# Reworked start-up of the recurrent loop: split load of the last recurrent weight chunk, step-0 candidate gate in its own PSUM bank, earlier third-window input products, first input block loaded from another queue

A Trainium2 kernel in raw Bass, reviewed for correctness before it was run.

## The reference

~~~python
import numpy as np
import jax
import jax.numpy as jnp
def _softmax(x, axis=-1):
    return jax.nn.softmax(x, axis=axis)
def _gelu(x):
    return jax.nn.gelu(x, approximate=True)
def _silu(x):
    return jax.nn.silu(x)
def _sigmoid(x):
    return jax.nn.sigmoid(x)
def _layernorm(x, axis=-1, eps=1e-05):
    m = jnp.mean(x, axis=axis, keepdims=True)
    v = jnp.var(x, axis=axis, keepdims=True)
    return (x - m) / jnp.sqrt(v + eps)
def _scatter_add(tgt, idx, src, axis=0):
    return tgt.at[idx].add(src)
def _segment_sum(src, seg, n):
    return jax.ops.segment_sum(src, seg, n)
kernel_name = 'mk_cond_resid_d2_seqx_r4_ea204d'
def setup_inputs(seed: int=0):
    np.random.seed(seed)
    _w = jnp.asarray
    def _rec_inputs():
        import jax
        import jax.numpy as jnp
        _rk = jax.random.key(seed)
        x = -0.000125 + 0.9999 * jax.random.normal(jax.random.fold_in(_rk, 1), (16, 256, 512), jnp.float32)
        _lenS = 256 - jax.random.randint(jax.random.fold_in(_rk, 7), (16,), 0, max(1, 256 // 4) + 1, jnp.int32)
        _lenS2 = 256 - jax.random.randint(jax.random.fold_in(_rk, 8), (16,), 0, max(1, 256 // 4) + 1, jnp.int32)
        cond_2048 = 0.000782532 + 0.100527 * jax.random.normal(jax.random.fold_in(_rk, 11), (16, 512), jnp.float32)
        return (x, cond_2048)
    x, cond_2048 = _rec_inputs()
    def _L0_cond_setup():
        import jax, jax.numpy as jnp
        import numpy as np
        key = jax.random.key(seed)
        k1, k2 = jax.random.split(key)
        B, T, C, K = (4, 1024, 512, 4)
        x = jax.random.normal(k1, (B, T, C), dtype=jnp.float32)
        w = jax.random.normal(k2, (K, 1, C), dtype=jnp.float32) * 0.1
        return {'x': x, 'w': w}
    _L0_cond_all = _L0_cond_setup()
    _L0_cond_in = {k: v for k, v in _L0_cond_all.items() if k in ()}
    del _L0_cond_all
    def _L1_cond_setup():
        import jax, jax.numpy as jnp
        import numpy as np
        B, T, D = (16, 128, 512)
        key = jax.random.key(seed)
        k0, k1, k2, k3 = jax.random.split(key, 4)
        scale = 1.0 / np.sqrt(D)
        return {'initial_state': jax.random.normal(k0, (B, D), jnp.float32), 'inputs': jax.random.normal(k1, (B, T, D), jnp.float32), 'W_ih': jax.random.normal(k2, (D, 3 * D), jnp.float32) * scale, 'W_hh': jax.random.normal(k3, (D, 3 * D), jnp.float32) * scale, 'b_ih': jnp.zeros((3 * D,), jnp.float32), 'b_hh': jnp.zeros((3 * D,), jnp.float32)}
    _L1_cond_all = _L1_cond_setup()
    _L1_cond_in = {k: v for k, v in _L1_cond_all.items() if k in ('W_ih', 'W_hh', 'b_ih', 'b_hh')}
    del _L1_cond_all
    return {'x': x, 'cond_2048': cond_2048, 'L1_cond_W_ih': _L1_cond_in['W_ih'], 'L1_cond_W_hh': _L1_cond_in['W_hh'], 'L1_cond_b_ih': _L1_cond_in['b_ih'], 'L1_cond_b_hh': _L1_cond_in['b_hh']}
def reference(x, cond_2048, L1_cond_W_ih, L1_cond_W_hh, L1_cond_b_ih, L1_cond_b_hh):
    import jax
    import jax.numpy as jnp
    def _L0_cond_ref(x, w):
        import jax, jax.numpy as jnp
        import numpy as np
        K = w.shape[0]
        C = x.shape[-1]
        y = jax.lax.conv_general_dilated(x, w, window_strides=(1,), padding=[(K - 1, 0)], dimension_numbers=('NHC', 'HIO', 'NHC'), feature_group_count=C)
        return y
    def _L1_cond_ref(initial_state, inputs, W_ih, W_hh, b_ih, b_hh):
        import jax, jax.numpy as jnp
        import numpy as np
        B, T, D = (16, 128, 512)
        def cell(h, x):
            gi = x @ W_ih + b_ih
            gh = h @ W_hh + b_hh
            i_r, i_z, i_n = jnp.split(gi, 3, axis=-1)
            h_r, h_z, h_n = jnp.split(gh, 3, axis=-1)
            r = jax.nn.sigmoid(i_r + h_r)
            z = jax.nn.sigmoid(i_z + h_z)
            n = jnp.tanh(i_n + r * h_n)
            h_new = (1.0 - z) * n + z * h
            return (h_new, h_new)
        xs = jnp.swapaxes(inputs, 0, 1)
        _, hs = jax.lax.scan(cell, initial_state, xs)
        return jnp.swapaxes(hs, 0, 1)
    x = x + _L0_cond_ref(x, cond_2048[:, None, :])
    x = x + _L1_cond_ref(cond_2048, x, L1_cond_W_ih, L1_cond_W_hh, L1_cond_b_ih, L1_cond_b_hh)
    return x
_drawn_inputs = setup_inputs
def setup_inputs(seed=0):
    import zlib
    import numpy as np
    out = dict(_drawn_inputs(seed))
    spreads = {'L1_cond_b_ih': (0.0, 0.1), 'L1_cond_b_hh': (0.0, 0.1)}
    factors = {}
    for name, (base, spread) in spreads.items():
        noise = np.random.default_rng([zlib.crc32(name.encode()), seed]).standard_normal(out[name].shape)
        drawn = base * np.exp(spread * noise) if base else spread * noise
        out[name] = jnp.asarray(drawn.astype(out[name].dtype))
    for name, factor in factors.items():
        out[name] = (out[name] * factor).astype(out[name].dtype)
    return out
~~~

## The kernel before

This version passed the check below.

~~~python
import concourse.bass as bass
from concourse import mybir
from contextlib import ExitStack
F32 = mybir.dt.float32
BF16 = mybir.dt.bfloat16
ALU = mybir.AluOpType
ACT = mybir.ActivationFunctionType
P = 128
J, C, D = 4, 4, 32
B, T, F = 16, 256, 512
K = 16
CB = C * B
H = 2
CH = C // H
HB = CH * B
G = 2 * CH
TB = 16
NB = T // TB
BANDED = range(1, C)
NQ = P // G
W2 = 2 * TB
LONG = [(a, min(a + W2, T)) for a in range(W2 + TB, T, W2)]
KEEP = 144
LAP = K - 1 + W2
QT = 4
NT = TB // QT
TAPS = 3 * K
FEW = 4
WARM = 6
LATE = 18
IDLE = {1: 4, 2: 2}
M2 = T // 2
RZ, IN, END = CH * D, 3 * CH * D, 4 * CH * D
Q = 3
STORES = [(n * TB, (n + 1) * TB) for n in range(NB - 1)] + [(T - 16, T - 8), (T - 8, T - 2), (T - 2, T)]
def build(nc, x, cond, w_ih, w_hh, b_ih, b_hh, out):
    assert J * D == P
    ctx = ExitStack()
    with ctx:
        def sb(name, shape, dt=F32):
            return ctx.enter_context(nc.sbuf_tensor(name, shape, dt))
        def pb(name, n=512):
            return ctx.enter_context(nc.psum_tensor(name, [P, n], F32))
        def sem(name):
            return ctx.enter_context(nc.semaphore(name))
        def halves(name):
            return [sem(f"{name}{f}") for f in range(H)]
        x1 = sb("x1", [P, C, KEEP * B])
        xs = sb("xs", [P, C, TB * B])
        xw = {c: sb(f"xw{c}", [P, NQ, 2, B]) for c in BANDED}
        tz = {c: sb(f"tz{c}", [P, NQ, G * K]) for c in BANDED}
        xb = [sb(f"xb{k}", [P, C, LAP * B]) for k in range(2)]
        cpad = sb("cpad", [P, C, TAPS])
        eye = sb("eye", [P, P])
        wih = sb("wih", [P, C, 3 * C, P])
        whh = sb("whh", [P, C, 4 * F])
        cnd = sb("cnd", [P, C, B])
        bih = sb("bih", [P, 3 * C])
        bhh = sb("bhh", [P, 3 * C])
        bcol = sb("bcol", [P, H, 4, CH])
        bc = sb("bc", [P, H, END])
        pre = sb("pre", [P, B])
        zeros = sb("zeros", [P, 512], BF16)
        gt = sb("gt", [P, H, G, D])
        gn = sb("gn", [P, 2, 2, H, CH, B, 2])
        rz = sb("rz", [P, H, 2, HB, 2])
        an = sb("an", [P, H, HB, 2])
        zcp = sb("zcp", [P, H, 2 * CH, B, 2])
        nzh = sb("nzh", [P, H, 2 * CH, B, 2])
        hp = sb("hp", [P, 2, 2 * C + 1, B, 2])
        pg = [[pb(f"pg{q}{f}") for f in range(H)] for q in range(Q)]
        pcv = [pb(f"pcv{q}") for q in range(2)]
        scratch = nc.dram_tensor("taps", (P, C, TAPS), F32)
        s_cnd = sem("s_cnd")
        s_small = sem("s_small")
        s_xs = sem("s_xs")
        s_wih = [sem(f"s_wih{c}") for c in range(C)]
        s_whh = [sem(f"s_whh{c}") for c in range(C)]
        s_whn = sem("s_whn")
        s_xw = {c: sem(f"s_xw{c}") for c in BANDED}
        s_xe = sem("s_xe")
        s_early = sem("s_early")
        s_xb = [[sem(f"s_xb{k}{c}") for c in range(C)] for k in range(len(LONG))]
        s_scr = sem("s_scr")
        s_tz = {c: sem(f"s_tz{c}") for c in BANDED}
        s_out = [sem(f"s_out{k}") for k in range(len(STORES))]
        s_zero = sem("s_zero")
        s_clear = sem("s_clear")
        s_cp = sem("s_cp")
        s_band = sem("s_band")
        s_bits = sem("s_bits")
        s_bcol = sem("s_bcol")
        s_bc = sem("s_bc")
        s_first = sem("s_first")
        s_eye = sem("s_eye")
        s_dg = sem("s_dg")
        s_c3 = sem("s_c3")
        s_ev = sem("s_ev")
        s_long = sem("s_long")
        s_cv = sem("s_cv")
        s_x1 = sem("s_x1")
        s_seed = halves("s_seed")
        s_gi = halves("s_gi")
        s_tin = halves("s_tin")
        s_gh = halves("s_gh")
        s_trz = halves("s_trz")
        s_tn = halves("s_tn")
        s_rz = halves("s_rz")
        s_zc = halves("s_zc")
        s_zh = halves("s_zh")
        s_an = halves("s_an")
        s_n = halves("s_n")
        s_h = halves("s_h")
        s_o = sem("s_o")
        block = ctx.enter_context(nc.Block())
        def h_of(t, c):
            return hp[:, (t + 1) % 2, 1:, :, 1].rearrange("p (c u) b -> p u c b", u=2)[:, 0, c]
        def diagonal(lag):
            return xb[0][:, :, :].rearrange("p c n -> p (c n)")[:, lag * P:(lag + 1) * P]
        def chunks(a):
            return a.rearrange("p (c b) -> p c b", b=B)
        def x1_of(c, a, b):
            return x1[:, c, a % KEEP * B:(a % KEEP + b - a) * B]
        def window(k):
            return xb[k % 2]
        def share(total, steps, t):
            a, b = steps
            return range(total * min(max(t - a, 0), b - a) // (b - a), total * min(max(t + 1 - a, 0), b - a) // (b - a))
        ROUNDS = {1: 4, 2: 6, 3: 8}
        TURNED = {1: (5, 7), 2: (7, 9), 3: (9, 12)}
        EARLY = (1, 12)
        SPANS = [(a - W2 - 4, a - 4) for a, _ in LONG]
        BAND = {1: 0, 2: 2, 3: 4}
        WINDOWS = {1: (1, 3), 2: (3, 5), 3: (5, 7)}
        PIECES = 4
        FIRST = [(lag, c) for lag in range(FEW) for c in range(C - 1)]
        REST = [(lag, c) for lag in range(K) for c in range(C - 1)]
        EVERY = [(lag, c) for c in range(C) for lag in range(K)]
        def arriving(k, c):
            at = SPANS[k][0] + W2 // C * c
            return (at - 3, at - 1) if k == c == 0 else (at - 6, at - 2)
        @block.sync
        def _(sp):
            def band(c, g):
                if c == BANDED[0] and g == 0:
                    sp.wait_ge(s_scr, 16)
                    sp.wait_ge(s_band, len(BANDED))
                sp.dma_start(tz[c][W2 * g:W2 * (g + 1), :, g * K:(g + 1) * K],
                             bass.AP(scratch, (g * C + c) * TAPS, [[1, W2], [G * C * TAPS, NQ], [1, K]])
                             ).then_inc(s_tz[c], 16)
            def load(c, q):
                i, g = divmod(q, G)
                sp.dma_start(xw[c][W2 * g:W2 * (g + 1), :, i, :],
                             x[:, c, TB * i * B:(TB * i + W2) * B].rearrange("(p e) (w b) -> e w p b", e=G, b=B)[g]
                             ).then_inc(s_xw[c], 16)
            def load_long(k, c, i):
                a, b = LONG[k]
                if i == c == k == 0:
                    sp.wait_ge(s_c3, 1)
                if i == c == 0 and k == 1:
                    sp.wait_ge(s_early, K)
                if i == 0 and k >= 2:
                    sp.wait_ge(s_long, len(EVERY) * (k - 2) + K * (c + 1))
                n = (K - 1 + b - a) * B
                at, to = n * i // PIECES, n * (i + 1) // PIECES
                first = (a - K + 1) * B
                sp.dma_start(window(k)[:, c, at:to], x[:, c, first + at:first + to]).then_inc(s_xb[k][c], 16)
            def store(k, c):
                a, b = STORES[k]
                sp.wait_ge(s_o, b)
                sp.dma_start(out[:, c, a * B:b * B], x1_of(c, a, b)).then_inc(s_out[k], 16)
            sp.dma_start(cnd[:, :, :], cond).then_inc(s_cnd, 16)
            sp.dma_start(xs[:, :, :], x[:, :, 0:TB * B]).then_inc(s_xs, 16)
            for c in range(C):
                sp.dma_start(wih[:, c, :, :], w_ih[:, c, :, :]).then_inc(s_wih[c], 16)
            for c in range(C):
                sp.dma_start(whh[:, c, F:], w_hh[:, c, :]).then_inc(s_whh[c], 16)
            for c in range(C):
                sp.wait_ge(s_whh[c], 16)
            sp.dma_start(xb[1][:, 0, :], x[:, 0, B:(W2 + TB) * B]).then_inc(s_xe, 16)
            for t in range(T):
                sp.wait_ge(s_h[0], t + 1)
                for c in BANDED:
                    if t == BAND[c]:
                        for g in range(G):
                            band(c, g)
                    for q in share(2 * G, WINDOWS[c], t):
                        load(c, q)
                for k in range(len(LONG)):
                    for c in range(C):
                        for i in share(PIECES, arriving(k, c), t):
                            load_long(k, c, i)
                for k, (a, b) in enumerate(STORES[:NB - 1]):
                    for c in share(C, (b, b + C), t):
                        store(k, c)
                for k, (a, b) in enumerate(STORES[NB - 1:-1], NB - 1):
                    if b == t:
                        sp.wait_ge(s_o, b)
                        sp.dma_start(out[:, :, a * B:b * B], x1_of(slice(None), a, b)).then_inc(s_out[k], 16)
            a, b = STORES[-1]
            sp.wait_ge(s_o, b)
            sp.dma_start(out[:, :, a * B:b * B], x1_of(slice(None), a, b)).then_inc(s_out[len(STORES) - 1], 16)
            for k in range(len(STORES)):
                sp.wait_ge(s_out[k], 16 * (C if k < NB - 1 else 1))
        @block.gpsimd
        def _(pool):
            pool.memset(cpad[:, :, :], 0.0).then_inc(s_cp, 1)
            pool.memset(eye[:, :], 1.0).then_inc(s_eye, 1)
            pool.wait_ge(s_eye, 1)
            pool.affine_select(eye[:, :], eye[:, :], [[-1, P]], ALU.is_equal, 0.0, base=0,
                               channel_multiplier=1).then_inc(s_eye, 1)
            pool.wait_ge(s_cnd, 16)
            pool.wait_ge(s_cp, 1)
            pool.tensor_copy(cpad[:, :, K:2 * K], cnd[:, :, :]).then_inc(s_cp, 1)
            pool.wait_ge(s_cp, 2)
            pool.tensor_scalar(cpad[:, :, 2 * K - 1:2 * K], cpad[:, :, 2 * K - 1:2 * K], 1.0, None,
                               ALU.add).then_inc(s_cp, 1)
            pool.memset(an[:, :, :, :], 0.0).then_inc(s_zero, 1)
            pool.memset(rz[:, :, :, :, :], 0.0).then_inc(s_zero, 1)
            pool.memset(zcp[:, :, :, :, :], 0.0).then_inc(s_zero, 1)
            pool.memset(nzh[:, :, :, :, :], 0.0).then_inc(s_zero, 1)
            pool.wait_ge(s_bc, H)
            for c in BANDED:
                pool.memset(tz[c][:, :, :], 0.0).then_inc(s_band, 1)
            def add_out(t):
                for f in range(H):
                    pool.wait_ge(s_h[f], t + 2)
                o = x1_of(slice(None), t, t + 1)
                pool.tensor_tensor(o, o, h_of(t, slice(None)), ALU.add).then_inc(s_o, 1)
            for t in range(T):
                for f in range(H):
                    pool.wait_ge(s_rz[f], t + 1)
                    pool.wait_ge(s_h[f], t + 1)
                    pool.tensor_tensor(nzh[:, f, ::2, :, 1], chunks(rz[:, f, 1, :, 1]),
                                       h_of(t - 1, slice(f * CH, (f + 1) * CH)),
                                       ALU.mult).then_inc(s_zh[f], 1)
                    if f == 0 and t:
                        add_out(t - 1)
            add_out(T - 1)
        @block.tensor
        def _(pe):
            def product(m, f, c):
                if m < 2 and f == 0:
                    pe.wait_ge(s_wih[c], 16)
                if m < 2 and c < C - 1:
                    pe.wait_ge(s_first, len(FIRST))
                if c == 0:
                    pe.wait_ge(s_seed[f], m + 1)
                    if FEW <= 2 * m < TB:
                        pe.wait_ge(s_first, len(FIRST) + len(REST))
                    elif TB <= 2 * m < LONG[0][0]:
                        pe.wait_ge(s_x1, NT * len(BANDED))
                        pe.wait_ge(s_early, K)
                    elif 2 * m >= LONG[0][0]:
                        pe.wait_ge(s_long, len(EVERY) * sum(a <= 2 * m for a, _ in LONG))
                for j in range(J):
                    i = pe.matmul(pg[m % Q][f][D * j:D * (j + 1), RZ:END], x1_of(c, 2 * m, 2 * m + 2),
                                  wih[:, c, :, :].rearrange("p (g k) (j d) -> p j g k d", g=3, j=J)
                                  [:, j, :, f * CH:(f + 1) * CH],
                                  start=False, stop=True, skip_group_check=True)
                if c == C - 1:
                    i.then_inc(s_gi[f], 1)
            def recur(t, f, c):
                for j in range(J):
                    i = pe.matmul(pg[t // 2 % Q][f][D * j:D * (j + 1), 0:IN],
                                  hp[:, t % 2, 2 * c + 1 - t % 2:2 * c + 3 - t % 2, :, 1].rearrange("p u b -> p (u b)"),
                                  whh[:, c, 0:3 * F].rearrange("p (g j f n) -> p j f g n", g=3, j=J, f=H)[:, j, f],
                                  start=False, stop=True, skip_group_check=True)
                return i
            def recur_first(f, c):
                hh = hp[:, 0, 2 * c + 1:2 * c + 3, :, 1].rearrange("p u b -> p (u b)")
                for j in range(J):
                    o = pg[0][f][D * j:D * (j + 1), :]
                    pe.matmul(o[:, RZ:IN], hh,
                              whh[:, c, F:3 * F].rearrange("p (g j f n) -> p j f g n", g=2, j=J, f=H)[:, j, f],
                              start=False, stop=True, skip_group_check=True)
                    i = pe.matmul(o[:, 0:RZ], hh,
                                  whh[:, c, 3 * F:].rearrange("p (j f n) -> p j f n", j=J, f=H)[:, j, f],
                                  start=False, stop=True, skip_group_check=True)
                return i
            def turn(c, r):
                k = c - BANDED[0]
                if r == 0:
                    pe.wait_ge(s_xw[c], 128)
                    pe.wait_ge(s_tz[c], 64)
                    if k >= 2:
                        pe.wait_ge(s_x1, NT * (k - 1))
                for j in range(J):
                    i = pe.matmul(pcv[k % 2][D * j:D * (j + 1), r * G * K:(r + 1) * G * K],
                                  xw[c][:, j * NQ // J + r, :, :].rearrange("p i b -> p (i b)"),
                                  tz[c][:, j * NQ // J + r, :], start=True, stop=True)
                if r == NQ // J - 1:
                    i.then_inc(s_cv, 1)
            def tap(lag, w, begin=False):
                return pe.matmul(pcv[0][:, lag * B:TB * B], w, xs[:, C - 1, 0:(TB - lag) * B],
                                 start=begin, stop=lag == K - 1, skip_group_check=True)
            pe.wait_ge(s_clear, 1)
            for q in range(Q):
                for f in range(H):
                    pe.matmul(pg[q][f][:, :], zeros[:, 0:P], zeros[:, :], start=True, stop=True).then_inc(s_bits, 1)
            for _ in range(WARM):
                pe.matmul(pcv[0][:, :], zeros[:, 0:P], zeros[:, :], start=True, stop=True)
            pe.wait_ge(s_xs, 16)
            pe.wait_ge(s_eye, 2)
            tap(0, eye[:, :], True)
            for lag in range(K):
                pe.wait_ge(s_dg, lag + 1)
                i = tap(lag, diagonal(lag))
            i.then_inc(s_c3, 1)
            for c in range(C):
                if c == C - 1:
                    pe.wait_ge(s_ev, 1)
                for m in range(2):
                    for f in range(H):
                        product(m, f, c)
            pe.wait_ge(s_tin[0], 1)
            pe.wait_ge(s_tin[1], 1)
            for f in range(H):
                pe.wait_ge(s_h[f], 1)
            for c in range(C):
                pe.wait_ge(s_whh[c], 16)
                if c < C - 1:
                    pe.wait_ge(s_whn, c + 1)
                for f in range(H):
                    if c < C - 1:
                        recur(0, f, c)
                    else:
                        recur_first(f, c).then_inc(s_gh[f], 1)
                for _ in range(IDLE.get(c, 0)):
                    pe.matmul(pcv[0][:, :], zeros[:, 0:P], zeros[:, :], start=True, stop=True)
            for c in range(C):
                product(2, 0, c)
            pe.wait_ge(s_whn, C)
            for t in range(1, T):
                m = t // 2
                if t % 2 == 0:
                    pe.wait_ge(s_tin[0], m + 1)
                    pe.wait_ge(s_tin[1], m + 1)
                pe.wait_ge(s_h[0], t + 1)
                recur(t, 0, 0)
                recur(t, 0, 1)
                recur(t, 1, 0)
                pe.wait_ge(s_h[1], t + 1)
                recur(t, 0, 2)
                recur(t, 0, 3).then_inc(s_gh[0], 1)
                recur(t, 1, 1)
                recur(t, 1, 2)
                recur(t, 1, 3).then_inc(s_gh[1], 1)
                for c in range(C):
                    if m + 2 < M2:
                        product(m + 2, t % 2, c)
                    for e, at in ROUNDS.items():
                        for r in range(2 * c, 2 * c + 2):
                            if t == at:
                                turn(e, r)
        @block.scalar
        def _(act):
            def seed(m, f):
                if m < Q:
                    act.wait_ge(s_bits, 2 * Q)
                    act.wait_ge(s_bc, H)
                else:
                    act.wait_ge(s_tn[f], 2 * (m - Q) + 2)
                act.activation(pg[m % Q][f][:, 0:END], bc[:, f, :], ACT.Copy).then_inc(s_seed[f], 1)
            act.dma_start(bih[:, :], b_ih).then_inc(s_small, 16)
            act.dma_start(bhh[:, :], b_hh).then_inc(s_small, 16)
            act.wait_ge(s_cp, 3)
            act.dma_start(scratch[:, :, :], cpad[:, :, :]).then_inc(s_scr, 16)
            act.wait_ge(s_eye, 2)
            act.wait_ge(s_cnd, 16)
            for lag in range(K):
                act.activation(diagonal(lag), eye[:, :], ACT.Copy, scale=cnd[:, C - 1, K - 1 - lag:K - lag]).then_inc(s_dg, 1)
            for m in range(Q):
                for f in range(H):
                    seed(m, f)
            act.wait_ge(s_c3, 1)
            act.activation(x1[:, C - 1, 0:TB * B], pcv[0][:, 0:TB * B], ACT.Copy).then_inc(s_ev, 1)
            act.activation(pre[:, :], cnd[:, 0, :], ACT.Sigmoid)
            for c in range(C):
                act.wait_ge(s_whh[c], 16)
                act.activation(whh[:, c, 0:F], whh[:, c, 3 * F:], ACT.Copy).then_inc(s_whn, 1)
            act.wait_ge(s_zero, 4)
            for t in range(T):
                u = slice(t % 2 * B, (t % 2 + 1) * B)
                for f in range(H):
                    act.wait_ge(s_trz[f], t + 1)
                    act.activation(rz[:, f, :, :, 1].rearrange("p g (c b) -> p (g c) b", b=B), gt[:, f, :, u],
                                   ACT.Sigmoid).then_inc(s_rz[f], 1)
                    act.activation(zcp[:, f, ::2, :, 1], gt[:, f, CH:, u],
                                   ACT.Sigmoid, scale=-1.0).then_inc(s_zc[f], 1)
                    act.wait_ge(s_an[f], t + 1)
                    act.activation(nzh[:, f, ::2, :, 0], chunks(an[:, f, :, 1]), ACT.Tanh).then_inc(s_n[f], 1)
                if t % 2 and t // 2 + Q < M2:
                    for f in range(H):
                        seed(t // 2 + Q, f)
        @block.vector
        def _(dve):
            def first(q):
                lag, c = FIRST[q]
                if lag:
                    dve.wait_ge(s_first, q - (C - 1) + 1)
                a, b = lag, FEW
                o = x1[:, c, a * B:b * B]
                dve.scalar_tensor_tensor(o, xs[:, c, (a - lag) * B:(b - lag) * B], cnd[:, c, K - 1 - lag:K - lag],
                                         o if lag else xs[:, c, a * B:b * B], ALU.mult, ALU.add).then_inc(s_first, 1)
            def rest(q):
                lag, c = REST[q]
                if lag:
                    dve.wait_ge(s_first, len(FIRST) + q - (C - 1) + 1)
                a, b = max(FEW, lag), TB
                o = x1[:, c, a * B:b * B]
                dve.scalar_tensor_tensor(o, xs[:, c, (a - lag) * B:(b - lag) * B], cnd[:, c, K - 1 - lag:K - lag],
                                         o if lag else xs[:, c, a * B:b * B], ALU.mult, ALU.add).then_inc(s_first, 1)
            def long(k, q):
                lag, c = EVERY[q]
                a, b = LONG[k]
                if lag == 0:
                    dve.wait_ge(s_xb[k][c], 16 * PIECES)
                if q == 0 and b > KEEP:
                    for n in range(max(a - KEEP, 0) // TB, (b - 1 - KEEP) // TB + 1):
                        dve.wait_ge(s_out[n], 16 * C)
                if lag:
                    dve.wait_ge(s_long, len(EVERY) * k + q)
                o, xx, n = x1_of(c, a, b), window(k), b - a
                now = xx[:, c, (K - 1) * B:(K - 1 + n) * B]
                dve.scalar_tensor_tensor(o, xx[:, c, (K - 1 - lag) * B:(K - 1 - lag + n) * B],
                                         cnd[:, c, K - 1 - lag:K - lag],
                                         o if lag else now, ALU.mult, ALU.add).then_inc(s_long, 1)
            def early(lag):
                if lag:
                    dve.wait_ge(s_early, lag)
                else:
                    dve.wait_ge(s_xe, 16)
                o, xx, n = x1_of(0, TB, TB + W2), xb[1], W2 * B
                dve.scalar_tensor_tensor(o, xx[:, 0, (K - 1 - lag) * B:(K - 1 - lag) * B + n],
                                         cnd[:, 0, K - 1 - lag:K - lag],
                                         o if lag else xx[:, 0, (K - 1) * B:(K - 1) * B + n],
                                         ALU.mult, ALU.add).then_inc(s_early, 1)
            def spread(c, q):
                k = c - BANDED[0]
                if q == 0:
                    dve.wait_ge(s_cv, k + 1)
                lo, hi = K - 1 - q * QT, K - 1 - q * QT - QT
                cols = pcv[k % 2][:, :].rearrange("p (d s) -> p s d", s=K)[:, lo:(hi if hi >= 0 else None):-1, :]
                o = x1[:, c, TB * B:(TB + W2) * B].rearrange("p (i t b) -> p t i b", i=2, b=B)[:, q * QT:(q + 1) * QT]
                dve.transpose(o, cols).then_inc(s_x1, 1)
            def transpose_in(m, f):
                dve.wait_ge(s_gi[f], m + 1)
                dve.transpose(gn[:, m % 2, :, f, :, :, 1].rearrange("p u c b -> p c u b"),
                              pg[m % Q][f][:, IN:END]).then_inc(s_tin[f], 1)
            def transpose_rz(t, f):
                dve.wait_ge(s_gh[f], t + 1)
                dve.transpose(gt[:, f, :, :].rearrange("p c r -> p (c r)"),
                              pg[t // 2 % Q][f][:, RZ:IN]).then_inc(s_trz[f], 1)
            def transpose_n(t, f):
                dve.transpose(gn[:, t // 2 % 2, :, f, :, :, 0].rearrange("p u c b -> p c u b"),
                              pg[t // 2 % Q][f][:, 0:RZ]).then_inc(s_tn[f], 1)
            def scan_n(t, f):
                dve.wait_ge(s_rz[f], t + 1)
                dve.wait_ge(s_tn[f], t + 1)
                dve.wait_ge(s_tin[f], t // 2 + 1)
                dve.tensor_tensor_scan(an[:, f].rearrange("p n s -> p (n s)"),
                                       rz[:, f, 0].rearrange("p n s -> p (n s)"),
                                       gn[:, t // 2 % 2, t % 2, f].rearrange("p c b s -> p (c b s)"),
                                       0.0, ALU.mult, ALU.add).then_inc(s_an[f], 1)
            def scan_h(t, f):
                dve.wait_ge(s_n[f], t + 1)
                dve.wait_ge(s_zh[f], t + 1)
                dve.wait_ge(s_zc[f], t + 1)
                if t > 1:
                    dve.wait_ge(s_o, t - 1)
                a, n = 2 * f * CH + 1, 2 * CH - 1
                dve.tensor_tensor_scan(hp[:, (t + 1) % 2, a:a + n].rearrange("p c b s -> p (c b s)"),
                                       zcp[:, f, 0:n].rearrange("p c b s -> p (c b s)"),
                                       nzh[:, f, 0:n].rearrange("p c b s -> p (c b s)"),
                                       0.0, ALU.mult, ALU.add).then_inc(s_h[f], 1)
            dve.memset(zeros[:, :], 0.0).then_inc(s_clear, 1)
            dve.memset(hp[:, :, :, :, :], 0.0).then_inc(s_clear, 1)
            dve.wait_ge(s_cnd, 16)
            dve.wait_ge(s_clear, 2)
            for f in range(H):
                dve.tensor_copy(h_of(-1, slice(f * CH, (f + 1) * CH)),
                                cnd[:, f * CH:(f + 1) * CH, :]).then_inc(s_h[f], 1)
            dve.wait_ge(s_small, 32)
            dve.tensor_copy(bcol[:, :, 3, :], bih[:, 2 * C:].rearrange("p (f k) -> p f k", f=H)).then_inc(s_bcol, 1)
            dve.tensor_copy(bcol[:, :, 0, :], bhh[:, 2 * C:].rearrange("p (f k) -> p f k", f=H)).then_inc(s_bcol, 1)
            for g in range(2):
                dve.tensor_tensor(bcol[:, :, 1 + g, :], bih[:, g * C:(g + 1) * C].rearrange("p (f k) -> p f k", f=H),
                                  bhh[:, g * C:(g + 1) * C].rearrange("p (f k) -> p f k", f=H),
                                  ALU.add).then_inc(s_bcol, 1)
            dve.wait_ge(s_bcol, 4)
            for f in range(H):
                dve.transpose(bc[:, f, :].rearrange("p (k d) -> p k d", d=D),
                              bcol[:, f].rearrange("p s k -> p (s k)").unsqueeze(2).to_broadcast([P, 4 * CH, D])
                              ).then_inc(s_bc, 1)
            dve.wait_ge(s_xs, 16)
            for q in range(len(FIRST)):
                first(q)
            for q in range(len(REST) - LATE):
                rest(q)
            dve.wait_ge(s_zero, 4)
            transpose_in(0, 0)
            transpose_in(0, 1)
            for q in range(len(REST) - LATE, len(REST)):
                rest(q)
            for t in range(T):
                transpose_rz(t, 0)
                transpose_n(t, 0)
                scan_n(t, 0)
                transpose_rz(t, 1)
                transpose_n(t, 1)
                scan_h(t, 0)
                scan_n(t, 1)
                if t == 0:
                    transpose_in(1, 0)
                m = (t + 1) // 2 + 1
                if m < M2:
                    transpose_in(m, 1 - t % 2)
                scan_h(t, 1)
                for c, steps in TURNED.items():
                    for q in share(NT, steps, t):
                        spread(c, q)
                for lag in share(K, EARLY, t):
                    early(lag)
                for k, steps in enumerate(SPANS):
                    for q in share(len(EVERY), steps, t):
                        long(k, q)
    return nc
def kernel(x, cond_2048, L1_cond_W_ih, L1_cond_W_hh, L1_cond_b_ih, L1_cond_b_hh):
    import numpy as np
    import concourse.bacc as bacc
    from concourse.bass_utils import run_bass_kernel_spmd
    def rows(a):
        return np.ascontiguousarray(np.asarray(a).reshape(J, C, D, -1).transpose(0, 2, 1, 3).reshape(P, C, -1))
    def bias(b):
        return np.ascontiguousarray(np.asarray(b).reshape(3, J, C, D).transpose(1, 3, 0, 2).reshape(P, 3 * C))
    w_ih = rows(L1_cond_W_ih).reshape(P, C, 3, J, C, D).transpose(0, 1, 2, 4, 3, 5).reshape(P, C, 3 * C, P)
    arrays = {
        "x": rows(np.asarray(x).transpose(2, 1, 0).reshape(F, T * B)),
        "cond": rows(np.asarray(cond_2048).T),
        "w_ih": np.ascontiguousarray(w_ih),
        "w_hh": rows(L1_cond_W_hh),
        "b_ih": bias(L1_cond_b_ih),
        "b_hh": bias(L1_cond_b_hh),
    }
    nc = bacc.Bacc("TRN2", target_bir_lowering=False, num_devices=1)
    args = [nc.dram_tensor(n, a.shape, F32, kind="ExternalInput").ap() for n, a in arrays.items()]
    out = nc.dram_tensor("out", (P, C, T * B), F32, kind="ExternalOutput").ap()
    build(nc, *args, out)
    r = run_bass_kernel_spmd(nc, [arrays], core_ids=[0])
    got = r.results[0]["out"].reshape(J, D, C, T, B).transpose(4, 3, 0, 2, 1)
    return np.ascontiguousarray(got.reshape(B, T, F))
~~~

## The change

The change shortens the path from the weight loads to the first recurrent step. The candidate-gate products of step 0 go into the idle bank `pcv[1]`, seeded with their bias, so step 0 needs none of the ScalarE weight copies, and the reset and update gates can be released before the last third of the last `whh` chunk arrives. The last `whh` chunk therefore comes in two DMAs, with `s_whl` for the second. Part of the input product of window 2 fills TensorE's waiting time, and the `xs` load moves to the ScalarE queue so that it is issued beside the weight loads.

~~~diff
--- before.py
+++ after.py
@@ -27,9 +27,9 @@
 TAPS = 3 * K
 FEW = 4
 WARM = 6
 LATE = 18
-IDLE = {1: 4, 2: 2}
+IDLE = {0: 3, 1: 4}
 M2 = T // 2
 RZ, IN, END = CH * D, 3 * CH * D, 4 * CH * D
 Q = 3
 STORES = [(n * TB, (n + 1) * TB) for n in range(NB - 1)] + [(T - 16, T - 8), (T - 8, T - 2), (T - 2, T)]
@@ -75,8 +75,9 @@
         s_small = sem("s_small")
         s_xs = sem("s_xs")
         s_wih = [sem(f"s_wih{c}") for c in range(C)]
         s_whh = [sem(f"s_whh{c}") for c in range(C)]
+        s_whl = sem("s_whl")
         s_whn = sem("s_whn")
         s_xw = {c: sem(f"s_xw{c}") for c in BANDED}
         s_xe = sem("s_xe")
         s_early = sem("s_early")
@@ -98,11 +99,13 @@
         s_ev = sem("s_ev")
         s_long = sem("s_long")
         s_cv = sem("s_cv")
         s_x1 = sem("s_x1")
+        s_seed_n = sem("s_seed_n")
         s_seed = halves("s_seed")
         s_gi = halves("s_gi")
         s_tin = halves("s_tin")
+        s_gn = sem("s_gn")
         s_gh = halves("s_gh")
         s_trz = halves("s_trz")
         s_tn = halves("s_tn")
         s_rz = halves("s_rz")
@@ -169,15 +172,15 @@
                 a, b = STORES[k]
                 sp.wait_ge(s_o, b)
                 sp.dma_start(out[:, c, a * B:b * B], x1_of(c, a, b)).then_inc(s_out[k], 16)
             sp.dma_start(cnd[:, :, :], cond).then_inc(s_cnd, 16)
-            sp.dma_start(xs[:, :, :], x[:, :, 0:TB * B]).then_inc(s_xs, 16)
             for c in range(C):
                 sp.dma_start(wih[:, c, :, :], w_ih[:, c, :, :]).then_inc(s_wih[c], 16)
-            for c in range(C):
+            for c in range(C - 1):
                 sp.dma_start(whh[:, c, F:], w_hh[:, c, :]).then_inc(s_whh[c], 16)
-            for c in range(C):
-                sp.wait_ge(s_whh[c], 16)
+            sp.dma_start(whh[:, C - 1, F:3 * F], w_hh[:, C - 1, 0:2 * F]).then_inc(s_whh[C - 1], 16)
+            sp.dma_start(whh[:, C - 1, 3 * F:], w_hh[:, C - 1, 2 * F:]).then_inc(s_whl, 16)
+            sp.wait_ge(s_whh[C - 1], 16)
             sp.dma_start(xb[1][:, 0, :], x[:, 0, B:(W2 + TB) * B]).then_inc(s_xe, 16)
             for t in range(T):
                 sp.wait_ge(s_h[0], t + 1)
                 for c in BANDED:
@@ -238,13 +241,15 @@
                         add_out(t - 1)
             add_out(T - 1)
         @block.tensor
         def _(pe):
-            def product(m, f, c):
+            def product(m, f, c, last=C - 1):
                 if m < 2 and f == 0:
                     pe.wait_ge(s_wih[c], 16)
                 if m < 2 and c < C - 1:
                     pe.wait_ge(s_first, len(FIRST))
+                if m == 2 and c == C - 1:
+                    pe.wait_ge(s_seed[f], m + 1)
                 if c == 0:
                     pe.wait_ge(s_seed[f], m + 1)
                     if FEW <= 2 * m < TB:
                         pe.wait_ge(s_first, len(FIRST) + len(REST))
@@ -257,25 +262,28 @@
                     i = pe.matmul(pg[m % Q][f][D * j:D * (j + 1), RZ:END], x1_of(c, 2 * m, 2 * m + 2),
                                   wih[:, c, :, :].rearrange("p (g k) (j d) -> p j g k d", g=3, j=J)
                                   [:, j, :, f * CH:(f + 1) * CH],
                                   start=False, stop=True, skip_group_check=True)
-                if c == C - 1:
+                if c == last:
                     i.then_inc(s_gi[f], 1)
             def recur(t, f, c):
                 for j in range(J):
                     i = pe.matmul(pg[t // 2 % Q][f][D * j:D * (j + 1), 0:IN],
                                   hp[:, t % 2, 2 * c + 1 - t % 2:2 * c + 3 - t % 2, :, 1].rearrange("p u b -> p (u b)"),
                                   whh[:, c, 0:3 * F].rearrange("p (g j f n) -> p j f g n", g=3, j=J, f=H)[:, j, f],
                                   start=False, stop=True, skip_group_check=True)
                 return i
-            def recur_first(f, c):
-                hh = hp[:, 0, 2 * c + 1:2 * c + 3, :, 1].rearrange("p u b -> p (u b)")
+            def recur_rz(f, c):
                 for j in range(J):
-                    o = pg[0][f][D * j:D * (j + 1), :]
-                    pe.matmul(o[:, RZ:IN], hh,
-                              whh[:, c, F:3 * F].rearrange("p (g j f n) -> p j f g n", g=2, j=J, f=H)[:, j, f],
-                              start=False, stop=True, skip_group_check=True)
-                    i = pe.matmul(o[:, 0:RZ], hh,
+                    i = pe.matmul(pg[0][f][D * j:D * (j + 1), RZ:IN],
+                                  hp[:, 0, 2 * c + 1:2 * c + 3, :, 1].rearrange("p u b -> p (u b)"),
+                                  whh[:, c, F:3 * F].rearrange("p (g j f n) -> p j f g n", g=2, j=J, f=H)[:, j, f],
+                                  start=False, stop=True, skip_group_check=True)
+                return i
+            def recur_n(f, c):
+                for j in range(J):
+                    i = pe.matmul(pcv[1][D * j:D * (j + 1), f * RZ:(f + 1) * RZ],
+                                  hp[:, 0, 2 * c + 1:2 * c + 3, :, 1].rearrange("p u b -> p (u b)"),
                                   whh[:, c, 3 * F:].rearrange("p (j f n) -> p j f n", j=J, f=H)[:, j, f],
                                   start=False, stop=True, skip_group_check=True)
                 return i
             def turn(c, r):
@@ -297,8 +305,9 @@
             pe.wait_ge(s_clear, 1)
             for q in range(Q):
                 for f in range(H):
                     pe.matmul(pg[q][f][:, :], zeros[:, 0:P], zeros[:, :], start=True, stop=True).then_inc(s_bits, 1)
+            pe.matmul(pcv[1][:, :], zeros[:, 0:P], zeros[:, :], start=True, stop=True).then_inc(s_bits, 1)
             for _ in range(WARM):
                 pe.matmul(pcv[0][:, :], zeros[:, 0:P], zeros[:, :], start=True, stop=True)
             pe.wait_ge(s_xs, 16)
             pe.wait_ge(s_eye, 2)
@@ -316,21 +325,27 @@
             pe.wait_ge(s_tin[0], 1)
             pe.wait_ge(s_tin[1], 1)
             for f in range(H):
                 pe.wait_ge(s_h[f], 1)
-            for c in range(C):
+            pe.wait_ge(s_seed_n, H)
+            for c in range(C - 1):
                 pe.wait_ge(s_whh[c], 16)
-                if c < C - 1:
-                    pe.wait_ge(s_whn, c + 1)
                 for f in range(H):
-                    if c < C - 1:
-                        recur(0, f, c)
-                    else:
-                        recur_first(f, c).then_inc(s_gh[f], 1)
+                    recur_rz(f, c)
+                    recur_n(f, c)
+                if c < H:
+                    product(2, c, C - 1, C - 2)
                 for _ in range(IDLE.get(c, 0)):
                     pe.matmul(pcv[0][:, :], zeros[:, 0:P], zeros[:, :], start=True, stop=True)
-            for c in range(C):
-                product(2, 0, c)
+            product(2, 0, 0, C - 2)
+            pe.wait_ge(s_whh[C - 1], 16)
+            for f in range(H):
+                recur_rz(f, C - 1).then_inc(s_gh[f], 1)
+            pe.wait_ge(s_whl, 16)
+            recur_n(0, C - 1)
+            recur_n(1, C - 1).then_inc(s_gn, 1)
+            for c in range(1, C - 1):
+                product(2, 0, c, C - 2)
             pe.wait_ge(s_whn, C)
             for t in range(1, T):
                 m = t // 2
                 if t % 2 == 0:
@@ -346,23 +361,24 @@
                 recur(t, 1, 1)
                 recur(t, 1, 2)
                 recur(t, 1, 3).then_inc(s_gh[1], 1)
                 for c in range(C):
-                    if m + 2 < M2:
-                        product(m + 2, t % 2, c)
+                    if m + 2 < M2 and not (t == 1 and c == C - 1):
+                        product(m + 2, t % 2, c, C - 2 if t == 1 else C - 1)
                     for e, at in ROUNDS.items():
                         for r in range(2 * c, 2 * c + 2):
                             if t == at:
                                 turn(e, r)
         @block.scalar
         def _(act):
             def seed(m, f):
                 if m < Q:
-                    act.wait_ge(s_bits, 2 * Q)
+                    act.wait_ge(s_bits, 2 * Q + 1)
                     act.wait_ge(s_bc, H)
                 else:
                     act.wait_ge(s_tn[f], 2 * (m - Q) + 2)
                 act.activation(pg[m % Q][f][:, 0:END], bc[:, f, :], ACT.Copy).then_inc(s_seed[f], 1)
+            act.dma_start(xs[:, :, :], x[:, :, 0:TB * B]).then_inc(s_xs, 16)
             act.dma_start(bih[:, :], b_ih).then_inc(s_small, 16)
             act.dma_start(bhh[:, :], b_hh).then_inc(s_small, 16)
             act.wait_ge(s_cp, 3)
             act.dma_start(scratch[:, :, :], cpad[:, :, :]).then_inc(s_scr, 16)
@@ -372,13 +388,15 @@
                 act.activation(diagonal(lag), eye[:, :], ACT.Copy, scale=cnd[:, C - 1, K - 1 - lag:K - lag]).then_inc(s_dg, 1)
             for m in range(Q):
                 for f in range(H):
                     seed(m, f)
+            for f in range(H):
+                act.activation(pcv[1][:, f * RZ:(f + 1) * RZ], bc[:, f, 0:RZ], ACT.Copy).then_inc(s_seed_n, 1)
             act.wait_ge(s_c3, 1)
             act.activation(x1[:, C - 1, 0:TB * B], pcv[0][:, 0:TB * B], ACT.Copy).then_inc(s_ev, 1)
             act.activation(pre[:, :], cnd[:, 0, :], ACT.Sigmoid)
             for c in range(C):
-                act.wait_ge(s_whh[c], 16)
+                act.wait_ge(s_whh[c] if c < C - 1 else s_whl, 16)
                 act.activation(whh[:, c, 0:F], whh[:, c, 3 * F:], ACT.Copy).then_inc(s_whn, 1)
             act.wait_ge(s_zero, 4)
             for t in range(T):
                 u = slice(t % 2 * B, (t % 2 + 1) * B)
@@ -452,10 +470,13 @@
                 dve.wait_ge(s_gh[f], t + 1)
                 dve.transpose(gt[:, f, :, :].rearrange("p c r -> p (c r)"),
                               pg[t // 2 % Q][f][:, RZ:IN]).then_inc(s_trz[f], 1)
             def transpose_n(t, f):
+                if t == 0:
+                    dve.wait_ge(s_gn, 1)
+                g = pg[t // 2 % Q][f][:, 0:RZ] if t else pcv[1][:, f * RZ:(f + 1) * RZ]
                 dve.transpose(gn[:, t // 2 % 2, :, f, :, :, 0].rearrange("p u c b -> p c u b"),
-                              pg[t // 2 % Q][f][:, 0:RZ]).then_inc(s_tn[f], 1)
+                              g).then_inc(s_tn[f], 1)
             def scan_n(t, f):
                 dve.wait_ge(s_rz[f], t + 1)
                 dve.wait_ge(s_tn[f], t + 1)
                 dve.wait_ge(s_tin[f], t // 2 + 1)
~~~

## The check

The check is the build for the chip, then a run in the instruction-level simulator with its race detector on. The run must end, and the outputs must be finite and agree with the reference within bounds. The ways it can end:

A. it passes
B. a data race: two accesses to the same memory (SBUF, PSUM or DRAM) that nothing orders, a PSUM bank conflict among them
C. a semaphore race: a wait that different increments can meet, or an increment or clear that is not ordered with a wait and can change what the wait sees
D. deadlock or hang: instructions wait on each other for ever, whether the build finds the cycle, the simulator stops, or the run times out
E. NaN or inf turns up in an output or on the way
F. wrong values: finite, but they differ from the reference by more than the check allows
G. a read of memory that was never written or still holds another tile's data, or an access out of bounds
H. the build refuses the kernel: no space, an operand or instruction that the hardware rules do not allow, or a check of the builder such as low-precision accumulation
I. the chip stops the program with an error

## The review, before the run

**`pcv[1]` as a new accumulator (least trusted).** Its uses come in this order:
- The zero matmul with `start=True` sets the written-bits of the whole bank and makes the seventh increment of `s_bits`.
- ScalarE seeds wait for `2 * Q + 1` = 7. Two Copies then write columns 0:64 and 64:128, giving `s_seed_n` = 2.
- TensorE waits `s_seed_n, H` before any `recur_n`. With `start=False` and the bits set, the products add onto the bias; the Trainium skill's PSUM page states that ScalarE writes leave those bits alone.
- No matmul with `start=True` touches this bank in between. `WARM`, the taps and `IDLE` all use `pcv[0]`.
- VectorE reads both column ranges after `s_gn` ≥ 1. That increment sits on the last matmul of `recur_n(1, C - 1)`, after every other `recur_n` in TensorE order.
- The next writer is `turn(2, r)` at t = 6. TensorE has by then waited `s_h[0]` ≥ 7, meaning `scan_h(5, 0)`. Both step-0 transposes come before it, and each `scan_n(0, f)` waits for its `s_tn`.

No two engines share the bank unordered.

**Step-0 values.** `recur_n` uses `whh[:, c, 3 * F:]` with the old (j, f, n) split: 64 columns per half. Rows u = 1 hold bias plus a product with the zeroed gap of `hp`. At t = 1, `transpose_n` reads `pg[0]`, whose u = 1 rows hold the seed plus step 1's products. It overwrites u = 0 of `gn` with bare bias, after `scan_n(0, f)` has used it. The values are correct.

**Split weights.** `whh[:, 3, F:3F]` is covered by `s_whh[3]`, and `whh[:, 3, 3F:]` by `s_whl`. `recur_rz(f, 3)` follows the first wait and `recur_n(·, 3)` the second. ScalarE's copy of chunk 3 waits `s_whl`. From t = 1, `recur` reads 0:3F after `s_whn` ≥ 4 and the earlier `s_whh` waits. The ranges that the DMAs and the copy write are disjoint.

**Window 2 products, bank `pg[2][f]`.** Chunk 3 is now first for each half, and `if m == 2 and c == C - 1` waits `s_seed[f]` ≥ 3. `x1` chunk 3 is complete from `s_ev`, and `wih[3]` was already awaited in `product(0, 0, 3)`. Half 0 gets chunks 3, 0, 1, 2. Half 1 gets 3 early and 0, 1, 2 at t = 1, where `not (t == 1 and c == C - 1)` prevents a double add. `last=C - 2` moves the increment to chunk 2, the final product in each half. `s_gi[f]` therefore still counts 1, 2, 3, and `transpose_in(2, f)` sees all four chunks.

**Deadlock.** `product(2, 0, 0, C - 2)` now precedes the `s_gh` increments and waits `s_first` = 12 + 48 = 60. VectorE reaches 60 before its t loop. On the way, loads and its own earlier work aside, it needs only `s_zero` and `s_gi[f]` ≥ 1, and the latter comes from `product(0, f, 3)`, already issued. ScalarE's seeds need `s_bits` and `s_bc`, both earlier. `s_whn` is no longer needed for step 0. No cycle is left.

**Bank conflicts around `s_gh`.** After `s_gh[0]`, VectorE reads `pg[0][0]` while TensorE writes `pg[0][1]`, `pcv[1]` and `pg[2][0]`, which are other banks. `recur(1, ·)` waits `s_h[0]` ≥ 2, after both `transpose_rz(0, ·)`. `seed(3, f)` still waits `s_tn[f]` ≥ 2, which `transpose_n(1, f)` supplies.

**`IDLE` on `pcv[0]`.** These matmuls follow the `s_ev` wait, so ScalarE has read its result. `turn(1)` comes at t = 4 on the same engine.

**`xs`.** It has one writer, and its readers on TensorE and VectorE still wait `s_xs` ≥ 16.

**Dropped waits on SyncE.** They only paced the `xb[1]` load; nothing had written `xb[1]` before, and `s_xe` still guards it.

**Resources.** There are eight PSUM banks, as before, and about 110 semaphores of the 256 on the core, of which some are reserved. SBUF is unchanged, and operand shapes match the former code.

Chances: A 94%, B 2%, C 0.5%, D 1%, E 0.3%, F 1%, G 0.5%, H 0.5%, I 0.2%.

Forecast: A.

## The result

The version passed the check.

## An earlier try

An earlier version of this change failed with a data race:

~~~text
PsumBankConflict: PSUM bank conflict (core 0): DVE READ(pg00) and the earlier PE WRITE(pg00) both use PSUM bank 0, partitions 0-31, and nothing orders them: the earlier instruction is PE instruction #145 and engine DVE is only synchronized with PE instructions through #140. Two engines may not access one 2048-byte PSUM bank within the same 32-partition quadrant at the same time, reads included and whether or not their bytes overlap (here partitions 0-31 on PE and 0-127 on DVE): the bank is one single-ported RAM per partition and the hardware does not arbitrate. On trn2 the NEFF runs to completion and NRT reports TRAINIUM_NC_ERROR_TYPE_PSUM_COLLISION (NRT_EXEC_COMPLETED_WITH_ERR, code 1004), a colliding read can return corrupted data and a colliding Activation or DVE write is mostly dropped; measured for every pairing of a PE write, an Activation read or write and a DVE read or write in one block, clean across quadrants and across banks. Order the two with a semaphore wait, or put them on different banks. (neuron-cc's scheduler fences such pairs, in a pass concourse does not run; Tile serializes the accesses to each PSUM bank.)
[cut]
~~~

From that version to this one:

~~~diff
--- before.py
+++ after.py
@@ -100,10 +100,11 @@
         s_long = sem("s_long")
         s_cv = sem("s_cv")
         s_x1 = sem("s_x1")
+        s_seed_n = sem("s_seed_n")
         s_seed = halves("s_seed")
         s_gi = halves("s_gi")
         s_tin = halves("s_tin")
-        s_gf = halves("s_gf")
+        s_gn = sem("s_gn")
         s_gh = halves("s_gh")
         s_trz = halves("s_trz")
         s_tn = halves("s_tn")
@@ -280,7 +281,7 @@
                 return i
             def recur_n(f, c):
                 for j in range(J):
-                    i = pe.matmul(pg[0][f][D * j:D * (j + 1), 0:RZ],
+                    i = pe.matmul(pcv[1][D * j:D * (j + 1), f * RZ:(f + 1) * RZ],
                                   hp[:, 0, 2 * c + 1:2 * c + 3, :, 1].rearrange("p u b -> p (u b)"),
                                   whh[:, c, 3 * F:].rearrange("p (j f n) -> p j f n", j=J, f=H)[:, j, f],
                                   start=False, stop=True, skip_group_check=True)
@@ -305,6 +306,7 @@
             for q in range(Q):
                 for f in range(H):
                     pe.matmul(pg[q][f][:, :], zeros[:, 0:P], zeros[:, :], start=True, stop=True).then_inc(s_bits, 1)
+            pe.matmul(pcv[1][:, :], zeros[:, 0:P], zeros[:, :], start=True, stop=True).then_inc(s_bits, 1)
             for _ in range(WARM):
                 pe.matmul(pcv[0][:, :], zeros[:, 0:P], zeros[:, :], start=True, stop=True)
             pe.wait_ge(s_xs, 16)
@@ -324,11 +326,12 @@
             pe.wait_ge(s_tin[1], 1)
             for f in range(H):
                 pe.wait_ge(s_h[f], 1)
+            pe.wait_ge(s_seed_n, H)
             for c in range(C - 1):
                 pe.wait_ge(s_whh[c], 16)
-                pe.wait_ge(s_whn, c + 1)
                 for f in range(H):
-                    recur(0, f, c)
+                    recur_rz(f, c)
+                    recur_n(f, c)
                 if c < H:
                     product(2, c, C - 1, C - 2)
                 for _ in range(IDLE.get(c, 0)):
@@ -336,10 +339,10 @@
             product(2, 0, 0, C - 2)
             pe.wait_ge(s_whh[C - 1], 16)
             for f in range(H):
-                recur_rz(f, C - 1).then_inc(s_gf[f], 1)
+                recur_rz(f, C - 1).then_inc(s_gh[f], 1)
             pe.wait_ge(s_whl, 16)
-            for f in range(H):
-                recur_n(f, C - 1).then_inc(s_gh[f], 1)
+            recur_n(0, C - 1)
+            recur_n(1, C - 1).then_inc(s_gn, 1)
             for c in range(1, C - 1):
                 product(2, 0, c, C - 2)
             pe.wait_ge(s_whn, C)
@@ -369,7 +372,7 @@
         def _(act):
             def seed(m, f):
                 if m < Q:
-                    act.wait_ge(s_bits, 2 * Q)
+                    act.wait_ge(s_bits, 2 * Q + 1)
                     act.wait_ge(s_bc, H)
                 else:
                     act.wait_ge(s_tn[f], 2 * (m - Q) + 2)
@@ -386,6 +389,8 @@
             for m in range(Q):
                 for f in range(H):
                     seed(m, f)
+            for f in range(H):
+                act.activation(pcv[1][:, f * RZ:(f + 1) * RZ], bc[:, f, 0:RZ], ACT.Copy).then_inc(s_seed_n, 1)
             act.wait_ge(s_c3, 1)
             act.activation(x1[:, C - 1, 0:TB * B], pcv[0][:, 0:TB * B], ACT.Copy).then_inc(s_ev, 1)
             act.activation(pre[:, :], cnd[:, 0, :], ACT.Sigmoid)
@@ -462,17 +467,15 @@
                 dve.transpose(gn[:, m % 2, :, f, :, :, 1].rearrange("p u c b -> p c u b"),
                               pg[m % Q][f][:, IN:END]).then_inc(s_tin[f], 1)
             def transpose_rz(t, f):
-                if t == 0:
-                    dve.wait_ge(s_gf[f], 1)
-                else:
-                    dve.wait_ge(s_gh[f], t + 1)
+                dve.wait_ge(s_gh[f], t + 1)
                 dve.transpose(gt[:, f, :, :].rearrange("p c r -> p (c r)"),
                               pg[t // 2 % Q][f][:, RZ:IN]).then_inc(s_trz[f], 1)
             def transpose_n(t, f):
                 if t == 0:
-                    dve.wait_ge(s_gh[f], 1)
+                    dve.wait_ge(s_gn, 1)
+                g = pg[t // 2 % Q][f][:, 0:RZ] if t else pcv[1][:, f * RZ:(f + 1) * RZ]
                 dve.transpose(gn[:, t // 2 % 2, :, f, :, :, 0].rearrange("p u c b -> p c u b"),
-                              pg[t // 2 % Q][f][:, 0:RZ]).then_inc(s_tn[f], 1)
+                              g).then_inc(s_tn[f], 1)
             def scan_n(t, f):
                 dve.wait_ge(s_rz[f], t + 1)
                 dve.wait_ge(s_tn[f], t + 1)
~~~

## Which parts matter

Each of these was run through the same check:

- the change without its part at lines 270 to 332 (from `def recur_first(f, c):`) of the kernel before: deadlocked ("DeadlockException: Deadlock detected! / simulate(): machine quiescent with 33 timeline(s) still parked — deadlock: /   core 0 I-16775: parked on SemWait { wait: SyncWait { sync_type: semaphore, id: 172, ant_name: Some("s_bits"), wait_mode: sem_ge_imm, wait_value: Some(7), wait_reg: None }, receive_overhead_ns: 4 }")
- the change without its part at lines 376 to 457 (from `act.wait_ge(s_c3, 1)`) of the kernel before: failed with a data race ("RaceCondition: Single-core race (core 0) / READ(whh) without proper synchronization with prior op WRITE(whh) that updates s_whl to 16, but this READ only waited on s_whl >= 0. The prior op is SDMA packets on HWDGE queue of SP (qSPDynamicHW) engines 0,1,2,3,4,5,6,7,8,9,10,11,12,13,14,15 (#9 on engine 0). / Prior Instruction I-61 :  SP DMACopy out=[dt.float32@whh_set+7680:[[8192, 128], [1, 512]]] in=[dt.float32@w_hh_set+5632:[[6144, 128], [1, 512]]] queue=qSPDynamicHW mode=Copy oob_is_err=True cce_op=AluOpType.bypass single_packet=False ant_dge_precooked=T")

## Why

The version passed the check. Five places carry the risk.

**Step 0's candidate gate has its own bank.** The earlier try wrote `recur_n` into `pg[0][f]`, columns 0:RZ. It released `transpose_rz(0, f)` with `s_gf`, raised by the last `recur_rz`. The later `recur_n(0, C - 1)` could still write that bank while VectorE read columns RZ:IN. The tool reported `DVE READ(pg00) and the earlier PE WRITE(pg00)`, with VectorE synchronized only through #140 and the write at #145. The write to partitions 0-31 fits `recur_n(0, C - 1)` at j = 0. The gap of five fits the four matmuls of `recur_rz(1, C - 1)` plus that one.

Disjoint columns did not help, because the rule goes by bank and quadrant. Now `recur_n` writes `pcv[1]`. After `s_gh[0]` reaches 1, TensorE writes `pg[0][1]`, `pcv[1]` and `pg[2][0]`. It next writes `pg[0][0]` in `recur(1, 0, 0)`, after `pe.wait_ge(s_h[0], t + 1)`.

**Both halves share `pcv[1]`, so one release must cover both.** `recur_n(1, C - 1).then_inc(s_gn, 1)` is the last step-0 write to the bank, and `dve.wait_ge(s_gn, 1)` precedes each step-0 read. An increment on `recur_n(0, C - 1)` instead would let VectorE read while half 1 is still writing, which is the earlier conflict in another bank (not run). The next writer is `turn(2, r)` at t = 6. TensorE has by then waited for `s_h[0]` of 7, and both step-0 reads come before that value.

**The bias seed.** The zero matmul with `start=True` into `pcv[1]` sets the bank's written-bits and raises `s_bits` to 7. ScalarE seeds only after `act.wait_ge(s_bits, 2 * Q + 1)`, and TensorE waits `s_seed_n, H` before `recur_n`. With the part at lines 270 to 332 left out, that matmul is gone and `s_bits` stops at 6. In code order, TensorE's six increments come first, and ScalarE's first `seed` then waits for 7. No later instruction raises `s_bits`, and the run parked on `wait_value: Some(7)`. This was a missing increment, not a cycle.

**The split weight chunk.** The second transfer fills `whh[:, C - 1, 3 * F:]` and raises only `s_whl`. ScalarE's copy reads exactly that range, hence `s_whh[c] if c < C - 1 else s_whl`. With the part at lines 376 to 457 left out, the old wait on `s_whh[C - 1]` stayed, and the tool reported a read that `only waited on s_whl >= 0`. The DMA's destination offset 7680 is 3 × 2048 + 3 × 512, the start of that range. TensorE's own reader, `recur_n(·, C - 1)`, follows `pe.wait_ge(s_whl, 16)`.

**Window 2's input products.** Each half still gets each chunk once. Half 0 takes 3, 0, 1, 2. Half 1 takes 3 early and 0, 1, 2 at t = 1. `not (t == 1 and c == C - 1)` stops a second addition of chunk 3, and `C - 2` puts `s_gi` on the last product. The extra wait on `s_seed[f]` for m = 2 keeps chunk 3 behind the bias seed. Dropping the guard would add chunk 3 twice in half 1 and give wrong numbers (not run).

The evidence does not test these products, the `xs` queue or `IDLE` one by one. The second left-out run stopped at the weight race, so it says nothing separate about the seed copies or `transpose_n` in the same part. No timing is shown.

## On a chip

No run on a chip is shown. The bias seed needs ScalarE writes to leave the written-bits set, which the Trainium skill's PSUM page reports as measured on trn2. Whether the new `IDLE` counts and the reordered loads make the start faster is open; no timing is shown.

## The review in hindsight

The review forecast A and was right. The deciding step was its trace of `pcv[1]` from the zero matmul through the seeds and `s_gn` to `turn(2, r)`. With it went the check that, after `s_gh[0]` and before `recur(1, ·)`, TensorE writes only "other banks". The earlier try failed on exactly that question, with `recur_n` still in `pg[0][f]`.

It also counted "the seventh increment of `s_bits`" and wrote "ScalarE's copy of chunk 3 waits `s_whl`". The two runs with parts left out broke at those two places.

It closed the window 2 products by listing the chunk order of each half and the guard against a double add. No run shown tests them apart, so among the runs shown the pass is their only support. No real flaw stands out.

## What to carry to other kernels

When a result is released in pieces, check by bank and quadrant what the producer still writes after the early increment; disjoint columns do not make it safe. Give the later piece another bank, and where halves share that bank, release it once after the last write.

When one transfer is split in two, find every reader of the second range and make it wait on the new semaphore, keeping the old wait where it also reads the first range. When a wait's threshold goes up by one, find the instruction that supplies the extra increment.
